# A change to a kernel

A Trainium2 kernel in raw Bass. Each change is traced through the code before it is run; then its result is given, and at the end why.

## The inputs

From the reference program:

~~~python
kernel_name = 'mk_xattn_ffn_d2_seqx_r4_8fef6e'
~~~

The reference program's inputs, by name, type and shape:

~~~text
x: float32 [2, 1024, 256]
ctx_1024: float32 [2, 77, 256]
L0_xattn_Wq: float32 [256, 256]
L0_xattn_bq: float32 [256]
L0_xattn_Wk: float32 [256, 256]
L0_xattn_bk: float32 [256]
L0_xattn_Wv: float32 [256, 256]
L0_xattn_bv: float32 [256]
L0_ffn_w_gate: float32 [1024, 256]
L0_ffn_w_up: float32 [1024, 256]
L0_ffn_w_down: float32 [256, 1024]
L1_xattn_Wq: float32 [256, 256]
L1_xattn_bq: float32 [256]
L1_xattn_Wk: float32 [256, 256]
L1_xattn_bk: float32 [256]
L1_xattn_Wv: float32 [256, 256]
L1_xattn_bv: float32 [256]
L1_xattn_Wo: float32 [256, 256]
L1_xattn_bo: float32 [256]
L1_ffn_Wqkv: float32 [6, 256, 3072]
L1_ffn_q_scale: float32 [6, 64]
L1_ffn_k_scale: float32 [6, 64]
L1_ffn_Wo: float32 [6, 1024, 256]
L1_ffn_ln_g: float32 [6, 256]
L1_ffn_ln_b: float32 [6, 256]
L1_ffn_W1: float32 [6, 256, 1364]
L1_ffn_b1: float32 [6, 1364]
L1_ffn_W2: float32 [6, 682, 256]
L1_ffn_b2: float32 [6, 256]
~~~

## The kernel

This version passes the check below. Parts that the changes do not touch are left out, as marked.

~~~python
from contextlib import ExitStack
import numpy as np
import concourse.bass as bass
from concourse import mybir
F32 = mybir.dt.float32
F32R = mybir.dt.float32r
BF16 = mybir.dt.bfloat16
I32 = mybir.dt.int32
ALU = mybir.AluOpType
ACT = mybir.ActivationFunctionType
AXIS_X = mybir.AxisListType.X
P = 128
SEQS = 2
TOKENS = 1024
TILES = TOKENS // P
DIM = 256
KC = DIM // P
DMA = 16
CTX = 77
HEADS = 16
HALF = HEADS // 2
# ... lines 22 to 28 left out
WINDOW = 64
QK_SCALE = 8.0
MASKED = -1.0e30
SLOTS = 512 // (HD + 1)
NORM_OPS = 4
FF = DIM * 4 * 2 // 3
FCH = 6
FS = -(-FF // FCH)
# ... lines 37 to 50 left out
        self.nc, self.all = nc, []
    def new(self, name):
        self.all.append(self.nc.alloc_semaphore(name))
        return self.all[-1]
    def __enter__(self):
        return self
    def __exit__(self, *error):
        if error[0] is None:
            self.nc.clear_and_free_semaphores(self.all)
            self.nc.all_engine_barrier()
def flat(nested):
    return [s for part in nested for s in (flat(part) if isinstance(part, (list, tuple)) else [part])]
def start_counts(engine, *per_tile, counts=1):
    for semaphore in flat(per_tile):
        engine.sem_inc(semaphore, counts)
class Early:
    def __init__(self, nc, ctx, counters):
        def sb(name, shape, dt=F32):
# ... lines 69 to 75 stand in the diff
            [counters.new(f"{n}_loaded") for n in ("attn_rest", "tables", "band")]
        self.cross_loaded = [counters.new(f"cross{n}_loaded") for n in range(2)]
    def cross_tensors(self, nc, ctx, n):
        def sb(name, shape, dt=F32):
            return ctx.enter_context(nc.sbuf_tensor(f"cross{n}_{name}", shape, dt))
        return (sb("w", [P, XATTN_COLS]), sb("cx", [CTX, SEQS + 1, DIM]), sb("head_rows", [P, HALF]),
                sb("masks", [P, TILES, CTX], BF16) if n else None)
class Item:
    def __init__(self, index, first_tile=0, before=None):
        self.seq, tile = index % SEQS, index // SEQS
        self.t = first_tile + tile
        self.before, self.this = before[tile:tile + 2] if before else (self.t + 1, self.t + 2)
        self.last_seq, self.last = 1 - self.seq, (self.this if self.seq else self.before)
def pipeline(engine, *stages):
    count = SEQS * TILES
    low, high = min(ahead for ahead, _ in stages), max(ahead for ahead, _ in stages)
    def step(number, item_of):
        for ahead, stage in stages:
            if 0 <= number + ahead < count:
                stage(item_of(number + ahead))
    first_full, full_pairs = -low, (count - high + low) // 2
    for number in range(-high, first_full):
        step(number, Item)
    with engine.Fori(0, full_pairs) as n:
        tiles = (high - low + 1) // 2 + 1
        before = [engine.snap(n + 1 + tile) for tile in range(tiles + 1)]
        for number in range(first_full, first_full + 2):
            step(number, lambda index: Item(index, n, before))
    for number in range(first_full + 2 * full_pairs, count - low):
        step(number, Item)
def stream_tile(stream, item):
    return stream[:, item.seq, bass.ds(item.t + 1, 1), :].rearrange("p o n -> p (o n)")
# ... lines 108 to 118 left out
def cross_attention(nc, stream, ident, early, tensors, score_scale, project, name, wqkv_raw=None, kept=None):
    ctx, counters = ExitStack(), Counters(nc)
    def sb(what, shape, dt=F32):
        return ctx.enter_context(nc.sbuf_tensor(f"{name}_{what}", shape, dt))
# ... lines 123 to 126 left out
    with counters, ctx:
        w, cx, head_rows, masks = tensors
        square = KC * DIM
        wq, wk, wv, wo = [w[:, i * square:(i + 1) * square].rearrange("p (c n) -> p c n", c=KC) for i in range(4)]
        at = 4 * square
        bq, bk = w[:, at:at + KC], w[:, at + KC:at + 2 * KC]
        bo = w[:, at + 2 * KC:at + 2 * KC + DIM]
        ident16 = sb("ident16", [P, P], BF16)
# ... lines 135 to 137 left out
        keys = [sb(f"keys{s}", [P, KC, HALF, CTX]) for s in range(SEQS)]
# ... lines 139 to 151 left out
        probs = [sb(f"probs{s}", [P, 2, HALF, CTX]) for s in range(SEQS)]
        probsT = [[sb(f"probsT{h}{s}", [CTX, HALF, P]) for s in range(SEQS)] for h in range(2)]
        o = [sb(f"o{s}", [P, HEADS, XD]) for s in range(SEQS)]
        oT = [sb(f"oT{s}", [P, KC, P]) for s in range(SEQS)]
        pairs = [ctx.enter_context(nc.psum_tensor(f"{name}_pair{g}", [P, 2, 512], F32)) for g in range(3)]
# ... lines 157 to 182 left out
        def _(pool):
# ... lines 184 to 195 left out
            def split_piece(item):
                width = QKV_COLS // (SEQS * TILES)
                cols = bass.ds((item.t * SEQS + item.seq) * width, width)
# ... lines 199 to 212 left out
        def _(dve):
            start_counts(dve, last_moments_ready, last_normed)
            start_counts(dve, moments_ready, xn_ready, top_ready, lowered, den_summed, den_inverted, o_normed, added)
            dve.tensor_copy(ident16[:], ident[:]).then_inc(consts_made, 1)
            dve.wait_ge(loaded, LOADS * DMA)
            for seq in range(SEQS):
# ... lines 219 to 221 left out
                for c in range(KC):
                    for h in range(HALF):
# ... lines 224 to 236 left out
            def lower_scores(half, item):
                seq, cols = item.seq, slice(half * HALF, (half + 1) * HALF)
                scores = pairs[1 + half][:, :, 0:HALF // 2 * CTX].rearrange("p b (h k) -> p b h k", k=CTX)
                dve.wait_ge(scores_ready[half][seq], item.this)
                dve.tensor_reduce(top[seq][:, cols], scores, AXIS_X, ALU.max).then_inc(top_ready[half][seq], 1)
# ... lines 242 to 244 left out
                dve.tensor_tensor(probs[seq][:, half].rearrange("p (b h) k -> p b h k", b=2), scores,
                                  top[seq][:, cols].rearrange("p (b h o) -> p b h o", b=2, o=1)
                                  .to_broadcast([P, 2, HALF // 2, CTX]), ALU.subtract).then_inc(lowered[half][seq], 1)
# ... lines 248 to 254 left out
            def values_out(item):
# ... lines 256 to 262 left out
                dve.tensor_tensor(o[seq][:], value_bank.rearrange("p (h d) -> p h d", d=XD),
                                  rden[seq][:].rearrange("p (h o) -> p h o", o=1).to_broadcast([P, HEADS, XD]),
# ... lines 265 to 297 left out
        def _(act):
# ... lines 299 to 304 left out
            if project:
                act.wait_ge(early.wqkv_loaded, 3 * DMA)
                for n in range(3):
                    cols = slice(n * QKV_COLS // 3, (n + 1) * QKV_COLS // 3)
# ... lines 309 to 340 left out
            def keep(item):
                act.wait_ge(last_normed[item.seq], item.before)
                act.wait_ge(added[item.seq], item.this)
                act.dma_start(kept[item.seq].rearrange("(t p) n -> p t n", p=P)[:, bass.ds(item.t, 1), :],
                              stream[:, item.seq, bass.ds(item.t + 1, 1), :]).then_inc(stored[item.seq], DMA)
# ... lines 346 to 355 left out
        def _(pe):
            mm, tr = pe.matmul, pe.transpose
# ... lines 358 to 364 left out
            for seq in range(SEQS):
                pe.wait_ge(cxT_copied, seq + 1)
                for c in range(KC):
                    for k in range(KC):
                        mm(small[seq][:, DIM + c * CTX:DIM + (c + 1) * CTX], wk[:, k, c * P:(c + 1) * P],
                           cxT[seq][:, k, :], start=(k == 0), stop=(k == KC - 1))
                for k in range(KC):
                    last = mm(pairs[seq][0:CTX, 0, 0:DIM], cxT[seq][:, k, :], wv[:, k, :],
# ... lines 373 to 382 left out
            def queries(item):
                pe.wait_ge(xnT_copied[item.seq], item.this)
                for c in range(KC):
                    for k in range(KC):
                        last = mm(q_bank[:, c * P:(c + 1) * P], wq[:, k, c * P:(c + 1) * P], xnT[item.seq][:, k, :],
                                  start=(k == 0), stop=(k == KC - 1))
                last.then_inc(qT_ready[item.seq], 1)
            def scores(half, item):
                seq = item.seq
                pe.wait_ge(qT_copied[seq], item.this)
                pe.wait_ge(lowered[half][item.last_seq], item.last)
                for b in range(2):
                    out = pairs[1 + half][:, b, 0:HALF // 2 * CTX]
                    if project:
                        mm(out, ident16[:], masks[:, bass.ds(item.t, 1), :].to_broadcast([P, HALF // 2, CTX]),
                           start=True, stop=False)
                    last = mm(out, qT[seq][:, half, :],
                              keys[seq][:, half, b * HALF // 2:(b + 1) * HALF // 2, :].rearrange("p h k -> p (h k)"),
                              start=not project, stop=True)
                last.then_inc(scores_ready[half][seq], 1)
            def turn_probs(half, item):
# ... lines 404 to 409 left out
                for h in range(HALF):
                    last = tr(pairs[0][0:CTX, h // 4, (h % 4) * P:(h % 4 + 1) * P], probs[seq][:, half, h, :], ident[:])
                last.then_inc(probsT_ready[half][seq], 1)
            def values(item):
# ... lines 414 to 417 left out
                for head in range(HEADS):
                    last = mm(value_bank[:, head * XD:(head + 1) * XD], probsT[head // HALF][seq][:, head % HALF, :],
# ... lines 420 to 428 left out
            def output(item):
                if project:
                    pe.wait_ge(oT_copied[item.seq], item.this)
                    for c in range(KC):
                        last = mm(y_bank, oT[item.seq][:, c, :], wo[:, c, :], start=(c == 0), stop=(c == KC - 1))
                    last.then_inc(y_ready[item.seq], 1)
            pipeline(pe, (-1, turn_o), (0, lambda item: turn_probs(0, item)), (1, lambda item: scores(0, item)),
                     (2, turn_xn), (-1, output), (0, lambda item: turn_probs(1, item)),
                     (1, lambda item: scores(1, item)), (2, queries), (0, values))
def bit_feed_forward(nc, stream, ident, raw, loaded, attn_w, wqkv_loaded):
    ctx, counters = ExitStack(), Counters(nc)
    def sb(what, shape, dt=F32):
        return ctx.enter_context(nc.sbuf_tensor(f"bit_{what}", shape, dt))
# ... lines 442 to 449 left out
    with counters, ctx:
# ... lines 451 to 453 left out
        sums, mean, scale = sb("sums", [P, 3]), sb("mean", [P, 3]), sb("scale", [P, 3])
        ones = sb("ones", [P, P])
        ident16 = sb("ident16", [P, P], BF16)
# ... lines 457 to 507 left out
        def _(dve):
# ... lines 509 to 511 left out
            dve.tensor_copy(ident16[:], ident[:]).then_inc(consts_made, 1)
# ... lines 513 to 608 left out
        def _(pe):
            mm, tr = pe.matmul, pe.transpose
# ... lines 611 to 613 left out
            mm(low_banks[0][:, 0:3], ones[:], sums[:], start=True, stop=True).then_inc(total_ready, 1)
            pe.wait_ge(ternary, 3)
            def turn_xq(item):
                pe.wait_ge(xq_ready[item.seq], item.this)
                pe.wait_ge(added[item.seq], item.before)
                for c in range(KC):
                    last = tr(turned_xq[item.seq][:, c * P:(c + 1) * P], xq[item.seq][:, c * P:(c + 1) * P], ident16[:])
                last.then_inc(xqT_ready[item.seq], 1)
            def gate_and_up(item):
                pe.wait_ge(xqT_copied[item.seq], item.this)
                for w, out, ready, freed in ((wg, gate_sum, gate_ready, silu_done), (wu, up_sum, up_ready, h_ready)):
                    pe.wait_ge(freed[item.last_seq], item.last)
                    for n in range(2):
                        for c in range(KC):
                            last = mm(out[:, n, :], xqT[item.seq][:, c, :], w[:, c, n * 512:(n + 1) * 512],
                                      start=(c == 0), stop=(c == KC - 1))
                    last.then_inc(ready[item.seq], 1)
            def turn_hq(item):
                pe.wait_ge(hq_ready[item.seq], item.this)
                pe.wait_ge(hqT_copied[item.seq], item.before)
                for c in range(IC):
                    last = tr(turned[item.seq][:, c * P:(c + 1) * P], hq[item.seq][:, c * P:(c + 1) * P], ident16[:])
                last.then_inc(hqT_ready[item.seq], 1)
            def down(item):
                pe.wait_ge(hqT_copied[item.seq], item.this)
                for c in range(IC):
                    last = mm(down_sum[item.seq], hqT[item.seq][:, c, :], wd[:, c, :], start=(c == 0), stop=(c == IC - 1))
                last.then_inc(down_ready[item.seq], 1)
            pipeline(pe, (1, gate_and_up), (-1, down), (2, turn_xq), (0, turn_hq))
def local_layers(nc, stream, ident, early, attn_w, ffn_w, rope_tables, depth):
    ctx, counters = ExitStack(), Counters(nc)
    def sb(name, shape, dt=F32):
        return ctx.enter_context(nc.sbuf_tensor(name, shape, dt))
# ... lines 647 to 650 left out
    with counters, ctx:
# ... lines 652 to 662 left out
        layer_tables, masks = early.tables, early.band
        ident16 = sb("ident16", [P, P], BF16)
# ... lines 665 to 669 left out
        one = sb("one", [P, 1])
# ... lines 671 to 675 left out
        sums = [sb(f"sums{s}", [P, 2 * HEADS]) for s in range(SEQS)]
# ... lines 677 to 693 left out
        probs = sb("probs", [P, 2, HALF, P])
        probsT_halves = sb("probsT", [P, 2, HALF, P])
# ... lines 696 to 708 left out
        pairs = [ctx.enter_context(nc.psum_tensor(f"pair{g}", [P, 2, 512], F32)) for g in range(3)]
# ... lines 710 to 773 left out
        LOAD = 3 * DMA
        class AttentionItem:
            def __init__(self, seq, t, before, this, b):
                self.seq, self.t, self.before, self.this, self.b = seq, t, before, this, b
        def items(engine, layer_tiles, two, tiles):
            first = engine.snap(layer_tiles + two * 2)
            count = [first] + [engine.snap(first + n) for n in range(1, tiles + 1)]
            return [AttentionItem(seq, two * 2 + b, count[b], count[b + 1], b % 2)
                    for b in range(tiles) for seq in range(SEQS)]
        def first_item(engine, layer_tiles):
            return AttentionItem(0, 0, layer_tiles, engine.snap(layer_tiles + 1), 0)
        def feed_forward(engine, layer_tiles, start, step):
            start(engine.snap(layer_tiles), engine.snap(layer_tiles + 1))
            with engine.Fori(0, TILES - 1) as t:
                before = engine.snap(layer_tiles + t)
                step(t, before, engine.snap(before + 1), engine.snap(before + 2))
            before = engine.snap(layer_tiles + TILES - 1)
            step(TILES - 1, before, engine.snap(layer_tiles + TILES), None)
        def attention(engine, layer_tiles, start, step):
# ... lines 793 to 804 stand in the diff
            return pairs[g][:, :, :].rearrange("p b (i k) -> p b i k", k=P)
        block = ctx.enter_context(nc.Block())
        @block.sync
        def _(sp):
            def load_shifted(seq, t, tile):
                sp.dma_start(xs[seq][:, 0:P], stream[:, seq, bass.ds(tile, 1), 0:P])\
                  .then_inc(xs_loaded[seq], DMA)
                sp.dma_start(xs[seq][1:P, P:DIM], stream[0:P - 1, seq, bass.ds(tile, 1), P:DIM])\
                  .then_inc(xs_loaded[seq], DMA)
                sp.dma_start(xs[seq][0:1, P:DIM], stream[P - 1:P, seq, bass.ds(t, 1), P:DIM])\
                  .then_inc(xs_loaded[seq], DMA)
            with sp.Fori(0, depth) as layer:
                layer_tiles = sp.snap(layer * TILES + 1)
                with sp.Fori(0, TILES // 2) as two:
                    first = sp.snap(layer_tiles + two * 2)
                    count = [first, sp.snap(first + 1), sp.snap(first + 2)]
                    for b in range(2):
                        before, this = count[b], count[b + 1]
                        t, tile = sp.snap(two * 2 + b), sp.snap(two * 2 + b + 1)
# ... lines 824 to 834 left out
                def load_next_wqkv(t, splits):
                    sp.wait_ge(w_lo_done, splits)
                    sp.wait_ge(probsT_ready[0][1], layer_end)
                    sp.dma_start(stage, attn_w[bass.ds(following, 1), :, bass.ds(t * SPLIT, SPLIT)]
                                 .rearrange("o p n -> p (o n)")).then_inc(stage_loaded, DMA)
                first = sp.snap(layer_tiles + 1)
                for seq in range(SEQS):
                    sp.wait_ge(attn_added[seq], first)
                    load_shifted(seq, 0, 1)
                with sp.Fori(0, TILES - 1) as t:
                    before = sp.snap(first + t)
# ... lines 846 to 860 left out
        def _(pool):
# ... lines 862 to 876 left out
            def refine_norms(i, seq, norms_before):
                cols = slice(i * HEADS, (i + 1) * HEADS)
# ... lines 879 to 889 left out
            def scale_by_norms(i, seq, this, norms):
# ... lines 891 to 893 left out
                pool.tensor_tensor(rot[i][:], rot[i][:], inv.to_broadcast([P, HEADS, HD]), ALU.mult)\
                    .then_inc(normed[i][seq], 1)
            def scale_tables():
                for i in range(4):
                    pool.tensor_tensor(layer_tables[:, i], layer_tables[:, i],
                                       head_scales[:, i].to_broadcast([P, TILES, HD]), ALU.mult)\
# ... lines 900 to 907 left out
            with pool.Fori(0, depth) as layer:
# ... lines 909 to 927 left out
                def start(before, this):
# ... lines 929 to 933 left out
                    ones = one[:].to_broadcast([P, SEQS * P])
                    pool.tensor_tensor(hidden[:, FCH - 1, :], ones, ones, ALU.mult).then_inc(ones_made, 1)
                def step(t, before, this, following):
                    if following is not None:
                        inverse_stds(this, following)
                    else:
                        pool.wait_ge(attn_w_loaded, (layer + 2) * DMA)
                        pool.wait_ge(tables_loaded, (layer + 2) * DMA)
                        scale_tables()
                    weights_lo(bass.ds(t * SPLIT, SPLIT), stage, this)
                feed_forward(pool, layer_tiles, start, step)
        @block.vector
        def _(dve):
# ... lines 947 to 949 left out
            dve.tensor_copy(ident16[:], ident[:]).then_inc(consts_made, 1)
# ... lines 951 to 953 left out
            def times_sin(i, item, last, pair=pairs[0]):
                product = pair[:, :, :].rearrange("p b (h d) -> p (b h) d", d=HD)
                sin = layer_tables[:, 2 * i + 1, bass.ds(item.t, 1), :]
# ... lines 957 to 959 left out
                dve.tensor_tensor(sin_part[i][:, :, 0:ROT], product[:, :, ROT:HD],
                                  sin[:, :, 0:ROT].to_broadcast([P, HEADS, ROT]), ALU.mult)
                dve.tensor_tensor(sin_part[i][:, :, ROT:HD], product[:, :, 0:ROT],
                                  sin[:, :, ROT:HD].to_broadcast([P, HEADS, ROT]), ALU.mult)
            def times_cos(i, item, last, pair=pairs[0]):
                product = pair[:, :, :].rearrange("p b (h d) -> p (b h) d", d=HD)
                cos = layer_tables[:, 2 * i, bass.ds(item.t, 1), :]
                if last:
                    dve.wait_ge((qT_ready, kT_ready)[i][last.seq], last.this)
                dve.tensor_tensor(rot[i][:], product, cos.to_broadcast([P, HEADS, HD]), ALU.mult)\
                    .then_inc(cos_done[i][item.seq], 1)
            def sum_squares(i, item):
                seq, cols = item.seq, slice(i * HEADS, (i + 1) * HEADS)
# ... lines 973 to 979 left out
            def lower_scores(item, half, last):
                seq = item.seq
                cols = slice(half * HALF, (half + 1) * HALF)
                scores = pairs[1 + half][:, :, :].rearrange("p b (i k) -> p (b i) k", k=P)
                dve.wait_ge(scores_ready[half][seq], item.this)
                dve.tensor_reduce(top[:, cols], scores, AXIS_X, ALU.max).then_inc(top_ready[half][seq], 1)
                dve.wait_ge(top_ready[half][seq], item.this)
                dve.wait_ge(probsT_ready[half][1 - seq], last)
                dve.tensor_tensor(probs[:, half], scores, top[:, cols].rearrange("p (h o) -> p h o", o=1)
                                  .to_broadcast([P, HALF, P]), ALU.subtract).then_inc(lowered[half][seq], 1)
            def values_out(item, last):
# ... lines 991 to 1000 left out
                dve.tensor_tensor(values_sum[:, 0:2 * SLOTS].rearrange("p (b h) d -> p b h d", b=2), most[:, :, :, 0:HD],
                                  rden[:, 0:2 * SLOTS].rearrange("p (b h o) -> p b h o", b=2, o=1)
                                  .to_broadcast([P, 2, SLOTS, HD]), ALU.mult)
                dve.tensor_tensor(values_sum[:, 2 * SLOTS:HEADS], rest[:, :, 0:HD],
                                  rden[:, 2 * SLOTS:HEADS].rearrange("p (h o) -> p h o", o=1)
                                  .to_broadcast([P, HEADS - 2 * SLOTS, HD]), ALU.mult).then_inc(o_normed[seq], 1)
# ... lines 1007 to 1025 left out
            with dve.Fori(0, depth) as layer:
                layer_tiles = dve.snap(layer * TILES + 1)
                all_scaled = dve.snap((layer + 1) * 4)
                def add_output(item):
# ... lines 1030 to 1032 left out
                    tile = stream[:, item.seq, bass.ds(item.t + 1, 1), :]
# ... lines 1034 to 1050 left out
                def start(first, second):
                    dve.wait_ge(tables_scaled, all_scaled)
                    for i in range(2):
                        times_sin(i, first, None, pairs[i])
                        times_cos(i, first, None, pairs[i])
                        sum_squares(i, first)
                    split_xT(second)
                def step(previous, item, following, second):
                    last = item.before if item.seq == 0 else item.this
                    if following:
                        times_sin(0, following, item)
                        times_cos(0, following, item)
                    lower_scores(item, 0, last)
                    if following:
                        sum_squares(0, following)
                    if second:
                        split_xT(second)
                    lower_scores(item, 1, last)
                    if following:
                        times_sin(1, following, item)
                        sum_squares(1, following)
                        times_cos(1, following, item)
                    if not following:
                        statistics(layer_tiles, layer_tiles + 1)
                    if not following:
                        normalise(layer_tiles, layer_tiles + 1)
                    values_out(item, last)
                    if previous:
                        add_output(previous)
                    split_oT(item)
                last_item = attention(dve, layer_tiles, start, step)
# ... lines 1082 to 1087 left out
                def step(t, before, this, following):
                    next_loaded = dve.snap((before + layer_tiles + TILES) * LOAD)
                    chunks = [dve.snap(before * 2 + 1), dve.snap(before * 2 + 2)]
                    if following is not None:
                        statistics(this, following)
                    for f in range(FCH):
                        if following is not None and f == 2:
                            normalise(this, following)
                        g, n = f // 2, FSIZES[f]
                        dve.wait_ge(gelu_done[g], chunks[f % 2])
                        dve.wait_ge(z_ready[1], before)
                        if f == FCH - 1:
                            dve.wait_ge(ones_made, layer + 1)
                        dve.scalar_tensor_tensor(hidden[0:n, f, :], pairs[g][0:n, f % 2, 0:DIM],
                                                 b1[0:n, f:f + 1], gate[0:n, f, :], ALU.add, ALU.mult)\
                            .then_inc(gated[g], 1)
                    if following is not None:
                        split_xnT(following)
                    else:
                        split_xT(first_item(dve, this))
                    for seq in range(SEQS):
                        dve.wait_ge(z_ready[seq], this)
                    for seq in range(SEQS):
                        dve.wait_ge(xs_loaded[seq], next_loaded)
                        dve.tensor_tensor(stream[:, seq, bass.ds(t + 1, 1), :],
                                          stream[:, seq, bass.ds(t + 1, 1), :],
                                          z_bank[seq].rearrange("p (o n) -> p o n", o=1), ALU.add)\
                            .then_inc(stream_final[seq], 1)
                    if following is None:
                        split_wo(layer + 2)
                feed_forward(dve, layer_tiles, start, step)
        @block.scalar
        def _(act):
# ... lines 1121 to 1132 left out
            def seed_norms(i, item):
                seq, cols = item.seq, slice(i * HEADS, (i + 1) * HEADS)
# ... lines 1135 to 1140 left out
            def copy_values(half, item):
# ... lines 1142 to 1144 left out
                act.activation(V[seq][item.b][:, half * HALF:(half + 1) * HALF, 0:HD],
                               v_bank.rearrange("p (h d) -> p h d", d=HD), ACT.Copy).then_inc(v_copied[seq], 1)
            def mix_values(item):
                seq, b = item.seq, item.b
                act.wait_ge(v_copied[seq], item.this * 2)
                act.dma_start(V[seq][1 - b][0:WINDOW], V[seq][b][0:WINDOW]).then_inc(v_mixed[seq], DMA)
# ... lines 1151 to 1182 left out
            with act.Fori(0, depth) as layer:
# ... lines 1184 to 1189 left out
                act.dma_start(fw[:], ffn_w[bass.ds(layer, 1), :, :].rearrange("o p n -> p (o n)"))\
                    .then_inc(ffn_w_loaded, DMA)
                def start(first, second):
                    for i in range(2):
                        square(i, first, None, pairs[i])
                        seed_norms(i, first)
                    copy_values(0, first)
                    copy_values(1, first)
                    copy_xT(second)
                    act.wait_ge(wo_lo_done, layer + 1)
                    copy_qT(first, None)
                    mix_values(first)
                def step(previous, item, following, second):
                    seq, this = item.seq, item.this
                    last = item.before if seq == 0 else this
                    if following:
                        square(0, following, item)
                    copy_kT(item)
                    if following:
                        copy_values(0, following)
                    if second:
                        copy_xT(second)
                    exponentials(item, 0)
                    if following:
                        seed_norms(0, following)
                        square(1, following, item)
                    copy_probsT(item, 0, last)
                    exponentials(item, 1)
                    copy_probsT(item, 1, last)
                    if not following:
                        act.wait_ge(ffn_w_loaded, (layer + 1) * DMA)
                        act.wait_ge(scores_ready[1][1], this)
                        act.activation(w1_hi_cols[:, :], fw[:, 0:W1_COLS], ACT.Copy).then_inc(w1_hi_done, 1)
                        scaled_xnT(first_xn_bank, layer_tiles, layer_tiles + 1)
                    if following:
                        copy_values(1, following)
                        seed_norms(1, following)
                        copy_qT(following, item)
                    act.wait_ge(oT_ready[seq], this)
                    if previous:
                        act.wait_ge(y_ready[previous.seq], previous.this)
                    act.activation(oT_hi[:].rearrange("p c n -> p (c n)"),
                                   pairs[1][:, :, :].rearrange("p b n -> p (b n)"), ACT.Copy)\
                        .then_inc(oT_copied[seq], 1)
                    if following:
                        mix_values(following)
# ... lines 1236 to 1248 left out
                attention(act, layer_tiles, start, step)
                act.preload_act_table(ACT.Gelu)
                def start(before, this):
# ... lines 1252 to 1257 left out
                    act.dma_start(aw[:], attn_w[bass.ds(following, 1), :, QKV_COLS:].rearrange("o p n -> p (o n)"))\
                        .then_inc(attn_w_loaded, DMA)
                def step(t, before, this, following):
                    chunks = [act.snap(before * 2 + 1), act.snap(before * 2 + 2)]
                    stage_loads = act.snap(before * DMA)
                    for f in range(FCH):
                        g, n = f // 2, FSIZES[f]
                        act.wait_ge(hidden_ready[g], chunks[f % 2])
                        act.wait_ge(gated[g], chunks[f % 2] - 1 if f % 2 else before * 2)
                        act.activation(gate[0:n, f, :], pairs[g][0:n, f % 2, DIM:2 * DIM], ACT.Gelu,
                                       bias=b1[0:n, FCH + f:FCH + f + 1]).then_inc(gelu_done[g], 1)
                    if following is not None:
                        scaled_xnT(xn_bank, this, following)
                    weights_hi(bass.ds(t * SPLIT, SPLIT), stage, stage_loads)
                    if following is None:
                        copy_xT(first_item(act, this))
                        wo_leading(layer + 2)
                feed_forward(act, layer_tiles, start, step)
        @block.tensor
        def _(pe):
            mm, tr = pe.matmul, pe.transpose
# ... lines 1279 to 1283 left out
            def project(out, seq, at):
                hi, lo, w_hi, w_lo = xT_hi[seq], xT_lo[seq], wqkv_hi[:, :, at:at + 512], wqkv_lo[:, :, at:at + 512]
                for c in range(KC):
                    mm(out, hi[:, c, :], w_hi[:, c, :], start=(c == 0), stop=False)
                    mm(out, hi[:, c, :], w_lo[:, c, :], start=False, stop=False)
                    final = mm(out, lo[:, c, :], w_hi[:, c, :], start=False, stop=(c == KC - 1))
# ... lines 1290 to 1293 left out
                final.then_inc(qk_ready[i][item.seq], 1)
            def value_half(half, item):
                project(v_bank, item.seq, 2 * INNER + half * 512).then_inc(v_ready[item.seq], 1)
            def turn(g, rows, ready):
                for c in range(INNER // P):
                    final = tr(pairs[g][:, c // 4, (c % 4) * P:(c % 4 + 1) * P], rows[:, c * P:(c + 1) * P], ident[:])
                final.then_inc(ready, 1)
            def output(item, part, parts):
                chunks = INNER // P // parts
                for c in range(part * chunks, (part + 1) * chunks):
                    mm(y_bank, oT_hi[:, c, :], wo_hi[:, c, :], start=(c == 0), stop=False)
                    mm(y_bank, oT_hi[:, c, :], wo_lo[:, c, :], start=False, stop=False)
                    final = mm(y_bank, oT_lo[:, c, :], wo_hi[:, c, :], start=False, stop=(c == INNER // P - 1))
                if part == parts - 1:
                    final.then_inc(y_ready[item.seq], 1)
            def turn_k(item):
                pe.wait_ge(normed[1][item.seq], item.this)
                turn(2, rot[1][:].rearrange("p h d -> p (h d)"), kT_ready[item.seq])
            def turn_q(item):
                pe.wait_ge(normed[0][item.seq], item.this)
                turn(0, rot[0][:].rearrange("p h d -> p (h d)"), qT_ready[item.seq])
# ... lines 1315 to 1323 stand in the diff
                        q, k, k_before = qT[rows, c, :], kT[seq][b][rows, c, :], kT[seq][1 - b][rows, c, :]
                        first, second = view[0:WINDOW, odd, i, :], view[WINDOW:P, odd, i, :]
                        kw = dict(start=False, stop=True, skip_group_check=True)
                        mm(first[:, 0:WINDOW], q[:, 0:WINDOW], k[:, 0:WINDOW], **kw)
                        mm(first[:, WINDOW:P], q[:, 0:WINDOW], k_before[:, WINDOW:P], **kw)
                        final = mm(second, q[:, WINDOW:P], k, **kw)
                final.then_inc(scores_ready[half][seq], 1)
            def value_slot(head):
                bank, at = (pairs[1][:, head // SLOTS], head % SLOTS) if head < 2 * SLOTS else \
                    (pairs[2][:, 0], head - 2 * SLOTS)
                return bank[:, at * (HD + 1):(at + 1) * (HD + 1)]
            def values(item, half):
                seq, b = item.seq, item.b
                for odd in range(2):
                    for i in range(HALF // 2):
                        at, head = odd * (HALF // 2) + i, half * HALF + 2 * i + odd
                        out = value_slot(head)
                        mm(out[0:WINDOW, :], probsT[half][:, at, 0:WINDOW], V[seq][1 - b][:, head, :],
                           start=True, stop=True)
                        final = mm(out[WINDOW:P, :], probsT[half][:, at, WINDOW:P], V[seq][b][:, head, :],
# ... lines 1344 to 1351 left out
            with pe.Fori(0, depth) as layer:
                layer_tiles = pe.snap(layer * TILES + 1)
                def start(first, second):
                    loads = pe.snap((first.before + layer_tiles - 1) * LOAD)
                    pe.wait_ge(xT_split[first.seq], first.this)
                    pe.wait_ge(w_lo_done, layer_tiles + 1)
                    query_or_key(0, first)
                    query_or_key(1, first, pairs[1])
                    for seq in range(SEQS):
                        pe.wait_ge(stream_final[seq], layer_tiles + TILES)
                    value_half(0, first)
                    pe.wait_ge(v_copied[first.seq], first.before * 2 + 1)
                    value_half(1, first)
                    turn_x(second, loads)
                    turn_q(first)
                def step(previous, item, following, second):
                    seq, this = item.seq, item.this
                    last = item.before if seq == 0 else this
                    pe.wait_ge(qT_copied[seq], this)
                    if following:
                        pe.wait_ge(xT_split[following.seq], following.this)
                        query_or_key(0, following)
                    turn_k(item)
                    if following:
                        pe.wait_ge(v_copied[seq], this * 2)
                        value_half(0, following)
                    if previous:
                        pe.wait_ge(oT_split[previous.seq], previous.this)
                    pe.wait_ge(kT_copied[seq], this)
                    for half in range(2):
                        scores(item, half)
                    if second:
                        loads = pe.snap((second.before + layer_tiles - 1) * LOAD)
                        pe.wait_ge(attn_added[seq], item.before)
                        turn_x(second, loads)
                    if following:
                        pe.wait_ge(cos_done[0][following.seq], following.this)
                        query_or_key(1, following)
                    pe.wait_ge(probs_ready[0][seq], this)
                    turn(1, probs[:, 0].rearrange("p i n -> p (i n)"), probsT_ready[0][seq])
                    if following:
                        pe.wait_ge(v_copied[following.seq], following.before * 2 + 1)
                        value_half(1, following)
                    pe.wait_ge(v_mixed[seq], item.before * DMA)
                    pe.wait_ge(probsT_copied[0][seq], this)
                    values(item, 0).then_inc(o_ready[0][seq], 1)
                    pe.wait_ge(probs_ready[1][seq], this)
                    turn(2, probs[:, 1].rearrange("p i n -> p (i n)"), probsT_ready[1][seq])
                    if not following:
                        turn_xn(first_xn_bank, layer_tiles + 1)
                    if previous:
                        if second:
                            pe.wait_ge(xT_split[second.seq], second.this)
                        else:
                            pe.wait_ge(attn_added[seq], item.before)
                        pe.wait_ge(wo_lo_done, layer + 1)
# ... lines 1408 to 1424 left out
                last_item = attention(pe, layer_tiles, start, step)
# ... lines 1426 to 1432 left out
                def step(t, before, this, following):
                    chunks_before = pe.snap(before * 2)
                    chunks = [pe.snap(before * 2 + 1), pe.snap(before * 2 + 2)]
                    pe.wait_ge(xnT_split, this)
                    for f in range(FCH):
                        g, n = f // 2, FSIZES[f]
                        pe.wait_ge(gated[g], chunks_before)
                        for side in range(2):
                            for c in range(KC):
                                at = side * FF + f * FS
                                out = pairs[g][0:n, f % 2, side * DIM:(side + 1) * DIM]
                                mm(out, w1_hi[:, c, at:at + n], x_hi[:, c, :, :], start=(c == 0), stop=False)
                                mm(out, w1_hi[:, c, at:at + n], x_lo[:, c, :, :], start=False, stop=False)
                                last = mm(out, w1_lo[:, c, at:at + n], x_hi[:, c, :, :], start=False,
                                          stop=(c == KC - 1))
                        last.then_inc(hidden_ready[g], 1)
                    if following is not None:
                        pe.wait_ge(attn_added[1], layer_tiles + TILES)
                        turn_xn(xn_bank, following)
                    else:
                        turn_x(first_item(pe, this), pe.snap((this * 2 - 1) * LOAD))
                    for seq in range(SEQS):
                        pe.wait_ge(stream_final[seq], before + TILES)
                    for seq in range(SEQS):
                        for f in range(FCH):
                            if seq == 0:
                                pe.wait_ge(gated[f // 2], chunks[f % 2])
                            n = FSIZES[f] + (f == FCH - 1)
                            last = mm(z_bank[seq], hidden[0:n, f, seq * P:(seq + 1) * P], w2[0:n, f, :],
                                      start=(f == 0), stop=(f == FCH - 1))
                        last.then_inc(z_ready[seq], 1)
                feed_forward(pe, layer_tiles, start, step)
def begin(nc, stream, ident, early, cross, bit_raw, x, context, xattn, head_rows, causal, bit_w, rope, band, attn_w):
    with Counters(nc) as counters, nc.Block() as block:
        ident_made = counters.new("ident_made")
        @block.sync
        def _(sp):
            for n in range(2):
                w, cx, rows_of_heads, masks = cross[n]
# ... lines 1472 to 1480 left out
                else:
                    sp.dma_start(masks[:], causal).then_inc(loaded, DMA)
            sp.dma_start(early.tables[:], rope).then_inc(early.tables_loaded, DMA)
            sp.dma_start(early.band[:], band).then_inc(early.band_loaded, DMA)
# ... lines 1485 to 1497 left out
def finish(nc, stream, kept, out):
    with (nc.sbuf_tensor("kept_rows", [P, SEQS, TILES, DIM], F32) as rows, Counters(nc) as counters,
# ... lines 1500 to 1502 left out
        def _(sp):
            for seq in range(SEQS):
                sp.dma_start(rows[:, seq], kept[seq].rearrange("(t p) n -> p t n", p=P)).then_inc(kept_loaded, DMA)
            for seq in range(SEQS):
                sp.wait_ge(summed_up, seq + 1)
                sp.dma_start(out[seq].rearrange("(t p) n -> p t n", p=P), rows[:, seq]).then_inc(out_stored, DMA)
            sp.wait_ge(out_stored, SEQS * DMA)
        @block.vector
        def _(dve):
            dve.wait_ge(kept_loaded, SEQS * DMA)
            for seq in range(SEQS):
                dve.tensor_tensor(rows[:, seq], rows[:, seq], stream[:, seq, 1:TILES + 1, :], ALU.add)\
                    .then_inc(summed_up, 1)
def build(nc, x, ctx_rows, xattn0, bit_w, xattn1, attn_w, ffn_w, rope, band, causal, head_rows, out):
    kept = nc.dram_tensor("kept", (SEQS, TOKENS, DIM), F32, kind="Internal").ap()
    with Counters(nc) as loads, ExitStack() as ctx:
# ... lines 1519 to 1521 left out
        with ExitStack() as first_parts:
            cross = [early.cross_tensors(nc, first_parts, n) for n in range(2)]
            raw = first_parts.enter_context(nc.sbuf_tensor("raw", [P, 3, KC * BIT_INNER], F32))
            begin(nc, stream, ident, early, cross, raw, x, ctx_rows, (xattn0, xattn1), head_rows, causal, bit_w, rope,
                  band, attn_w)
            cross_attention(nc, stream, ident, early, cross[0], 1.0 / 16.0, False, "first")
            bit_feed_forward(nc, stream, ident, raw, early.bit_loaded, attn_w, early.wqkv_loaded)
            cross_attention(nc, stream, ident, early, cross[1], 1.0 / 4.0, True, "second", raw, kept)
        local_layers(nc, stream, ident, early, attn_w, ffn_w, rope, DEPTH)
        finish(nc, stream, kept, out)
def rope_constants():
    f = np.float32
    half = np.arange(0, HD, 2, dtype=f)
    inv_freq = (f(1.0) / np.power(f(10000.0), half / f(HD))).astype(f)
    t = np.arange(TOKENS, dtype=f)
    freqs = (t[:, None] * inv_freq[None, :]).astype(f)
    freqs = np.concatenate([freqs, freqs], -1)
    base = ((half + f(0.4 * HD)) / f(1.4 * HD)).astype(f)
    power = ((t - f(TOKENS // 2)) / f(WINDOW // 2)).astype(f)
    scale = np.power(base[None, :], power[:, None]).astype(f)
    scale = np.concatenate([scale, scale], -1)
    cos, sin = np.cos(freqs).astype(f), np.sin(freqs).astype(f)
    sin = sin * np.concatenate([-np.ones(ROT, f), np.ones(ROT, f)])
    inv = f(1.0) / scale
    tables = f(0.5) * np.stack([cos * scale * f(QK_SCALE), sin * scale * f(QK_SCALE), cos * inv, sin * inv])
    return np.ascontiguousarray(tables.reshape(4, TILES, P, HD).transpose(2, 0, 1, 3).astype(f))
# ... lines 1548 to 1559 stand in the diff
    out = {}
    attn = np.empty((DEPTH, P, ATTN_COLS), np.float32)
    ffn = np.zeros((DEPTH, P, FFN_COLS), np.float32)
    for n in range(DEPTH):
        q, k = x["L1_ffn_q_scale"][n], x["L1_ffn_k_scale"][n]
        turned = [np.concatenate([s[ROT:], s[:ROT]]) for s in (q, k)]
        scales = np.stack([q, turned[0], k, turned[1]])
        attn[n, :, :QKV_COLS] = rows(x["L1_ffn_Wqkv"][n]).reshape(P, -1)
        attn[n, :, QKV_COLS:QKV_COLS + WO_COLS] = rows(x["L1_ffn_Wo"][n]).reshape(P, -1)
        attn[n, :, QKV_COLS + WO_COLS:] = scales.reshape(1, -1)
        ffn[n, :, :W1_COLS] = rows(x["L1_ffn_W1"][n]).reshape(P, -1)
        at = W1_COLS
        for f in range(FCH):
            ffn[n, :FSIZES[f], at:at + DIM] = x["L1_ffn_W2"][n][f * FS:f * FS + FSIZES[f]]
            at += DIM
        ffn[n, FSIZES[-1], at - DIM:at] = x["L1_ffn_b2"][n]
        ffn[n, :, at:at + KC] = x["L1_ffn_ln_g"][n].reshape(KC, P).T
        ffn[n, :, at + KC:at + 2 * KC] = x["L1_ffn_ln_b"][n].reshape(KC, P).T
        at += 2 * KC
        for side in range(2):
            for f in range(FCH):
                a = side * FF + f * FS
                ffn[n, :FSIZES[f], at + side * FCH + f] = x["L1_ffn_b1"][n][a:a + FSIZES[f]]
    out["attn_w"], out["ffn_w"] = attn, ffn
    out["x"], out["ctx_rows"] = x["x"], x["ctx_1024"]
    for n in range(2):
        name = f"L{n}_xattn_"
        turn = (lambda w: w.T) if n else (lambda w: w)
        pack = np.zeros((P, XATTN_COLS + DIM), np.float32)
        at = 0
        for which in ("Wq", "Wk", "Wv") + ("Wo",) * n:
            pack[:, at:at + KC * DIM] = rows(turn(x[name + which])).reshape(P, -1)
            at += KC * DIM
        at = 4 * KC * DIM
        pack[:, at:at + KC] = x[name + "bq"].reshape(KC, P).T
        pack[:, at + KC:at + 2 * KC] = x[name + "bk"].reshape(KC, P).T
        if n:
            pack[:, at + 2 * KC:XATTN_COLS] = x[name + "bo"]
        pack[:, XATTN_COLS:] = x[name + "bv"]
        out[f"xattn{n}"] = pack
    out["bit_w"] = np.concatenate([rows(x[f"L0_ffn_w_{which}"].T).reshape(P, -1) for which in ("gate", "up", "down")], 1)
    query, key = np.arange(TOKENS), np.arange(CTX)
    seen = (key[None, :] <= query[:, None]).reshape(TILES, P, CTX).transpose(1, 0, 2)
    out["causal"] = np.where(seen, 0.0, MASKED).astype(mybir.dt.np(BF16))
    out["head_rows"] = (np.arange(P)[:, None] // XD == np.arange(HALF)[None, :]).astype(np.float32)
    out["rope"] = rope_constants()
    out["band"] = band_constants()
    return out
INPUTS = ("x", "ctx_rows", "xattn0", "bit_w", "xattn1", "attn_w", "ffn_w", "rope", "band", "causal", "head_rows")
def kernel(**inputs):
# ... lines 1610 to 1615 left out
    arrays = {f"in_{name}": _np.ascontiguousarray(laid[name]) for name in INPUTS}
# ... lines 1617 to 1622 left out
~~~

## The check

Each version is built for the chip and then run in the instruction-level simulator with its race detector on. The run must end, and the outputs must be finite and agree with the reference within bounds. A version can fail by a data race, a semaphore race, a deadlock, NaN or inf, wrong values, a read of memory that it has not written, or a refusal by the build. The simulator fills memory that was never written with NaN and refuses most reads of bytes that still belong to an earlier tile.

## Change 1, to the kernel above

~~~diff
--- before.py
+++ after.py
@@ -69,7 +69,7 @@
             return ctx.enter_context(nc.sbuf_tensor(name, shape, dt))
         self.attn_rest = sb("attn_rest", [P, ATTN_COLS - QKV_COLS])
         self.tables = sb("layer_tables", [P, 4, TILES, HD])
-        self.band = sb("band_masks", [P, TILES, P], BF16)
+        self.band = sb("band_masks", [P, 2, 2, P], BF16)
         self.wqkv_hi, self.wqkv_lo = [sb(f"wqkv_{part}", [P, QKV_COLS], F32R) for part in ("hi", "lo")]
         self.x_loaded, self.bit_loaded, self.wqkv_loaded = [counters.new(f"{n}_loaded") for n in ("x", "bit", "wqkv")]
         self.attn_rest_loaded, self.tables_loaded, self.band_loaded = \
@@ -793,12 +793,13 @@
             these = items(engine, layer_tiles, 0, 2)
             start(these[0], these[1])
             step(None, these[0], these[1], these[2])
+            step(these[0], these[1], these[2], these[3])
             with engine.Fori(0, TILES // 2 - 1) as two:
                 these = items(engine, layer_tiles, two, 4)
-                for i in range(1, 5):
+                for i in range(2, 6):
                     step(these[i - 1], these[i], these[i + 1], these[i + 2])
             these = items(engine, layer_tiles, TILES // 2 - 1, 2) + [None] * 2
-            for i in range(1, 4):
+            for i in range(2, 4):
                 step(these[i - 1], these[i], these[i + 1], these[i + 2])
             return these[3]
         def scores_view(g):
@@ -1315,9 +1316,12 @@
             def scores(item, half):
                 seq, b = item.seq, item.b
                 view = scores_view(1 + half)
-                mask = masks[:, bass.ds(item.t, 1), :].to_broadcast([P, HALF // 2, P])
+                tile = 0 if isinstance(item.t, int) and item.t == 0 else 1
                 for odd in range(2):
-                    mm(view[:, odd], ident16[:], mask, start=True, stop=False, skip_group_check=True)
+                    for query in range(2):
+                        rows, out = (slice(at * WINDOW, (at + 1) * WINDOW) for at in (query ^ odd, query))
+                        mask = masks[rows, tile, odd:odd + 1, :].to_broadcast([WINDOW, HALF // 2, P])
+                        mm(view[out, odd], ident16[rows, rows], mask, start=True, stop=False, skip_group_check=True)
                 for i in range(HALF // 2):
                     for odd in range(2):
                         rows, c = slice(odd * HD, (odd + 1) * HD), half * (HALF // 2) + i
@@ -1548,12 +1552,13 @@
 def band_constants():
     i, k = np.arange(WINDOW)[:, None], np.arange(WINDOW)[None, :]
     own, past = k <= i, k >= i
-    ok = np.zeros((TILES, P, P), bool)
+    ok = np.zeros((2, P, P), bool)
     ok[:, :WINDOW, :WINDOW] = own
     ok[1:, :WINDOW, WINDOW:] = past
     ok[:, WINDOW:, :WINDOW] = past
     ok[:, WINDOW:, WINDOW:] = own
-    return np.ascontiguousarray(np.where(ok, 0.0, MASKED).transpose(1, 0, 2)).astype(mybir.dt.np(BF16))
+    ok = np.stack([ok, np.roll(ok, WINDOW, 1)], 1)
+    return np.ascontiguousarray(np.where(ok, 0.0, MASKED).transpose(2, 0, 1, 3)).astype(mybir.dt.np(BF16))
 def lay_out(x):
     def rows(w):
         return w.reshape(-1, P, w.shape[-1]).transpose(1, 0, 2)
~~~

### Trace

1. The hunks, in order.
 - `self.band` shrinks from `[P, TILES, P]` to `[P, 2, 2, P]` BF16, that is 2048 to 1024 bytes per partition. It reaches the layers as `masks = early.band`.
 - `attention` peels one more step before its `Fori`; the loop range moves from `range(1, 5)` to `range(2, 6)`, the tail from `range(1, 4)` to `range(2, 4)`. This touches every engine that calls `attention`.
 - `scores` replaces one 128-row mask matmul per bank by two 64x64 ones on `ident16[rows, rows]`, into `pairs[1]` and `pairs[2]`, and picks the mask by a build-time `tile`.
 - `band_constants` builds two tiles, each plain and rolled by `WINDOW`, and transposes them to the new layout.

2. Shapes of the table. `ok` is `(2, P, P)` as (tile, query, key). `np.roll(ok, WINDOW, 1)` rolls queries. `np.stack([...], 1)` gives (tile, odd, query, key), and `transpose(2, 0, 1, 3)` gives (query, tile, odd, key), `[128, 2, 2, 128]`. That equals the buffer, and `sp.dma_start(early.band[:], band)` copies whole to whole. The DRAM tensor's declaration is in the left-out lines 1610 to 1622, though `arrays` is formed from `laid[name]`.

3. Do the rolled rows hold the right queries? For `odd` = 0, `rows` equals `out`, so output row q receives table row q. For `odd` = 1 and `query` = 0, `rows` is 64:128 and `out` is 0:64. Output row q receives rolled row q+64, which is `ok[q]`. For `query` = 1, `rows` is 0:64; output row 64+j receives rolled row j, which is `ok[(j-64) mod 128]` = `ok[64+j]`. The diagonal block `ident16[rows, rows]` is a 64x64 identity, so the values pass through exactly.

4. Are two tiles enough? In the old table `ok[1:, :WINDOW, WINDOW:] = past` was alike for every tile from 1 up, and every other assignment was alike for all tiles. Index 0 is tile 0 and index 1 the rest, as `tile` chooses.

5. Is `item.t` a Python int exactly where tile 0 is scored? `items` builds `two * 2 + b`. In the peeled call `two` is 0, so the four items are (seq 0, t 0), (seq 1, t 0), (seq 0, t 1), (seq 1, t 1). The two peeled steps score items 0 and 1, both with int t = 0, so `tile` is 0. Inside `Fori`, t is an expression in the loop variable and `tile` becomes 1; tile 0 must then never be scored there.
 - `two` = 0: items 2 to 5 have t = 1, 1, 2, 2.
 - `two` = 1: t = 3, 3, 4, 4.
 - `two` = 2: t = 5, 5, 6, 6.
 - Tail, `two` = 3: items 2 and 3 have int t = 7, 7, not 0.
 The total is 2 + 12 + 2 = 16 steps, once each. Had the old range stayed, (seq 1, t 0) would have come from the loop with mask 1; the peel removes that.

6. List bounds and neighbours. In the loop `i + 2` reaches 7, and four tiles by two sequences give indices 0 to 7. In the tail, `these` has 4 items plus 2 None; i = 3 reads indices 4 and 5. At i = 2 `following` is item 3 and `second` None; at i = 3 both are None, as before. `previous` in the peeled step is item 0; at loop entry it is item 1 of the same enumeration. The last loop trip ends on (seq 1, t 6), and the tail's `these[1]` is (seq 1, t 6).

7. Semaphore values. `this` and `before` come from `count[b]` with `first = layer_tiles + two * 2`. For the peeled (seq 1, t 0), `before` is `layer_tiles` and `this` is `layer_tiles + 1`, the values the old loop's first trip made from `two` = 0. Buffer parity `b % 2` follows t in both forms. The increments are the same instructions in the same order on each engine; only the unrolling boundary moves. No wait is removed, `pe.wait_ge(kT_copied[seq], this)` still standing before `scores`.

8. Operand legality. `masks[rows, tile, odd:odd+1, :]` is [64, 1, 128], broadcast to [64, 4, 128], 512 columns. `view[out, odd]` is one bank of [64, 4, 128] fp32, 2048 bytes. Stationary and moving operands both start at partition 0 or 64; outputs likewise. The tiles (0,0), (64,64), (64,0) and (0,64) are the four that the score products use already: `q[rows, ...]` with `first` at 0:64 and `second` at 64:128, for either `odd`. The `rows` rebound later belongs to the next loop and harms nothing.

9. Accumulation bits. The Trainium skill's PSUM page says a starting matmul clears bits over the bank and the quadrants it writes, and sets them for its columns there. Does the second mask matmul into a bank wipe the first? The first covers quadrants 0 and 1, the second 2 and 3. Together they set all 512 columns of all quadrants before the `start=False` products, so those add.

10. Could row tiles collide in a bank? The masks run as (r0, c0, bank 0), (r64, c64, bank 0), (r64, c0, bank 1), (r0, c64, bank 1). The PSUM page quotes the vendor against different row tiles in one bank at once; the measured error is for one bank and quadrant. Here concurrent writers of a bank sit in different quadrants, so the measured conflict is absent, while the vendor's wider wording stays a residue.

11. And the products after them? `second` for odd 0 runs on (r0, c64) into bank 0's upper half, which (r64, c64) masked. It must follow the bank 1 mask on its own tile (r0, c64), issued later than that bank 0 mask, and the TensorE page says matmuls start and complete in program order. For odd 1, `second` on (r64, c64) comes later still, behind `second` of odd 0.

12. Space and registers. SBUF falls by 1 KiB. The peeled step's `pe.snap` of `loads` outside the loop takes the place of the one in the tail's dropped step; the loop keeps its five counts. The register limit is not stated by the Trainium skill, and the number of snaps stays the same.

13. Weighing: indices, mask rows, bits and counts all close. The riskiest new access is the pair of mask writes from different row tiles into one bank, closed by `(query ^ odd, query)`, which puts them in separate quadrants. The change should run and agree with the reference.

Verdict before the run: it passes the check (chance of passing: 87 in 100).

### Result

The version failed with a data race.

~~~text
PsumBankConflict: PSUM bank conflict (core 0): PE WRITE(pair1) and the earlier PE WRITE(pair1) both use PSUM bank 2, partitions 64-95, and nothing orders them: the earlier instruction is PE instruction #1997 and engine PE is only synchronized with PE instructions through #1989. PSUM collision: two Tensor Engine matmuls from different row tiles (stationary operands at SBUF partitions 64 and 0, tiling mode 64x64) write the same PSUM bank quadrant (partitions 64-127 and 64-127) without ordering. The PE array runs different row tiles of one tiling mode concurrently; on trn2 this is NRT error 1004 (PSUM_COLLISION) at 4 or more fp32 columns per matmul and silently wrong sums at 1-2 columns.
Prior Instruction I-5176 :  PE Matmult out=[dt.float32@pair1_set+65536:[[1024, 64], [1, 512]]] in=[dt.bfloat16@band_masks_set+32768:[[512, 64], [0, 4], [1, 128]], dt.bfloat16@ident16_set+8256:[[128, 64], [1, 64]]] start_tensor_calc=True stop_tensor_calc=False tile_size=(64, 64) tile_position=(64, 64) 
Current Instruction I-5181 :  PE Matmult out=[dt.float32@pair1_set+65536:[[1024, 64], [1, 128]]] in=[dt.float32@kT00_set:[[1024, 64], [1, 128]], dt.float32@attn_rest_set+64:[[2304, 64], [1, 64]]] start_tensor_calc=False stop_tensor_calc=True tile_size=(64, 64) tile_position=(0, 64) 
~~~

## Trying a fix

The message names two PE writes to bank 2, partitions 64-127. Earlier I-5176 is the mask for `odd` 0, `query` 1: `query ^ odd` is 1, so its operands start at partition 64, position (64, 64). Current I-5181 is `second` for `odd` 0, whose `q[rows, ...]` starts at 0, position (0, 64). Steps 10 and 11 compared the masks with each other, then trusted queue order against the products; different row tiles run concurrently. The line with `(query ^ odd, query)` set it off. Bank 1 has the same slip at `query` 1, from row tile 0 against 64. A repair must keep each bank on its products' row tile, `odd`, and still supply the right queries. The stored planes suffice: partitions of half `odd` hold query half `query` in plane `query ^ odd`. This also covers `half` 1.

~~~diff
--- before.py
+++ after.py
@@ -1320,6 +1320,7 @@
                 for odd in range(2):
                     for query in range(2):
-                        rows, out = (slice(at * WINDOW, (at + 1) * WINDOW) for at in (query ^ odd, query))
-                        mask = masks[rows, tile, odd:odd + 1, :].to_broadcast([WINDOW, HALF // 2, P])
+                        rows, out = (slice(at * WINDOW, (at + 1) * WINDOW) for at in (odd, query))
+                        plane = query ^ odd
+                        mask = masks[rows, tile, plane:plane + 1, :].to_broadcast([WINDOW, HALF // 2, P])
                         mm(view[out, odd], ident16[rows, rows], mask, start=True, stop=False, skip_group_check=True)
                 for i in range(HALF // 2):
~~~

Bank `odd` is now written in `scores` only from row tile `odd`, by masks and products alike, and each output half keeps one tile from mask to product. Plane 0 gives matching halves and plane 1 the rolled ones, so every output row gets its own mask. Shapes, space and counts stay. The remaining risk is a later fault hidden by the early stop, such as a change of tiling mode in a bank; it looks small. Chance of passing: 90 in 100.

The patched version passed the check.

The run confirms the row-tile pairing; it was not run on a chip. The patch cures the fault without a new wait and keeps the small table, the peeled step and the 64x64 masks. One word is too strong: "A repair must keep each bank on its products' row tile". A synchronisation between mask and product, or the old 128-row mask, would also answer the rule. The failing message names only the `odd` 0 bank of `half` 0; the passing run also went through bank 1 and `half` 1.

## Why change 1 failed

The deciding rule is in the message and on the Trainium skill's PSUM page: different row tiles of one tiling mode may not write one bank quadrant without synchronisation. Before the change, the mask was a full 128-row matmul, outside the 64x64 mode, and each bank's products used only row tile `odd`. The PSUM page measured error 1004 or wrong sums for this kind of pair on a chip; this pair's overlap there is not run.

The trace in hindsight. Step 11 reached the exact pair, then closed it wrongly: "It must follow the bank 1 mask on its own tile (r0, c64), issued later than that bank 0 mask" and "matmuls start and complete in program order". Ordered starts and ends were taken as absence of overlap. The TensorE page shows different row tiles running concurrently, with starts about 4 ns apart. The PSUM page leaves row-tile synchronisation to software, and in-order issue supplies no wait.

Writing the row tile beside each half of each bank would have shown it. In bank `odd`, the `query` = 1 half gets its mask from row tile `1 ^ odd` and its products from row tile `odd`; for `query` = 0 both are `odd`.

Step 10 rightly separated the mask writes by quadrant, and step 13 then ranked that pair as the riskiest, past the mask-to-product pair. Steps 2 to 7 and step 9, on the table, indices, counts and accumulation bits, hold against the printed lines, and the patched version keeps what they describe except the pairing of mask plane and row half.

To carry over. When a full-array matmul is split into row tiles, list the row tile of every matmul that writes each PSUM bank and quadrant, accumulating ones included. Two different row tiles of one tiling mode there need a synchronisation, and TensorE program order does not count as one.
